# A change to a kernel

A Trainium2 kernel in Tile for eight cores. Each change is traced through the code before it is run; then its result is given, and at the end why.

## The inputs

From the reference program:

~~~python
kernel_name = 'mk_adj_ffn_d1_adj_r2_3ab2ab'
~~~

The reference program's inputs, by name, type and shape, before any split over the cores:

~~~text
x: bfloat16 [1354, 256]
adj: bfloat16 [1354, 1354]
L0_gnn_weight: bfloat16 [256, 256]
L0_gnn_bias: bfloat16 [256]
L0_ffn_router_w: bfloat16 [256, 8]
L0_ffn_router_b: bfloat16 [8]
L0_ffn_w1: bfloat16 [8, 256, 512]
L0_ffn_b1: bfloat16 [8, 512]
L0_ffn_wg: bfloat16 [8, 512, 512]
L0_ffn_bg: bfloat16 [8, 512]
L0_ffn_wv: bfloat16 [8, 512, 512]
L0_ffn_bv: bfloat16 [8, 512]
L0_ffn_w2: bfloat16 [8, 512, 256]
L0_ffn_b2: bfloat16 [8, 256]
~~~

## The kernel

This version passes the check below. Lines that stand in the diff are not repeated here, as marked.

~~~python
import numpy as np
import concourse.bass as bass
from concourse import mybir
from concourse.masks import make_identity
F32 = mybir.dt.float32
BF = mybir.dt.bfloat16
ALU = mybir.AluOpType
ACT = mybir.ActivationFunctionType
GROUPS = [list(range(8))]
NTOK = 1354
D = 256
H = 512
NB = 42
Q = NB // 3
BASE = NTOK - 8 * NB
DUP = 8 * 128 - BASE
KB = 8 * Q
OWN = 128 + NB
CORES = ("core_a", "core_b", "hbm")
def input_shard_spec():
    e3 = (CORES, None, None)
    e2 = (CORES, None)
    return {
        "L0_ffn_w1": e3,
        "L0_ffn_wg": e3,
        "L0_ffn_wv": e3,
        "L0_ffn_w2": e3,
        "L0_ffn_b1": e2,
        "L0_ffn_bg": e2,
        "L0_ffn_bv": e2,
    }
def kernel(tc, ins, outs):
    nc = tc.nc
    out = outs[0]
    x, adj = ins["x"], ins["adj"]
    W, gb = ins["L0_gnn_weight"], ins["L0_gnn_bias"]
    rw, rb = ins["L0_ffn_router_w"], ins["L0_ffn_router_b"]
    w1, wg, wv, w2 = (ins["L0_ffn_" + k] for k in ("w1", "wg", "wv", "w2"))
    b1, bg, bv, b2 = (ins["L0_ffn_" + k] for k in ("b1", "bg", "bv", "b2"))
    with (
        tc.sbuf_pool(name="sb", bufs=1) as sb,
        tc.tile_pool(name="work", bufs=2) as wk,
        tc.psum_pool(name="pmm", bufs=4) as pmm,
        tc.psum_pool(name="py", bufs=2) as py,
        tc.psum_pool(name="pm", bufs=2) as pm,
        tc.manual_schedule(
            engines={mybir.EngineType.PE, mybir.EngineType.Activation, mybir.EngineType.DVE, mybir.EngineType.Pool}
        ),
    ):
        def T(shape, dt, name):
            return sb.tile(shape, dt, name=name)
        V, A, G, PE = nc.vector, nc.scalar, nc.gpsimd, nc.tensor
        pid = nc.sync.partition_id()
        w1s = T([128, 2, H], BF, "w1s")
        A.dma_start(out=w1s[:], in_=w1[0].rearrange("(m p) c -> p m c", p=128))
        pida = nc.scalar.partition_id()
        PB = DUP // 3
        adjs = T([128, 11, OWN], BF, "adjs")
        xk = T([128, 11, D], BF, "xk")
        xA = T([128, D], BF, "xA")
        xB = T([NB, D], BF, "xB")
        Wb = T([128, 2, D], BF, "Wb")
# ... lines 63 to 72 stand in the diff
        G.dma_start(out=rbr[:], in_=rb[:].unsqueeze(0))
        G.memset(xk[0:PB, 8:11, :], 0.0)
        rowsA = adj[0:1024, :].rearrange("(k p) c -> p k c", p=128)
        rowsB = adj[BASE:NTOK, :].rearrange("(p f) c -> p f c", f=3)
        nc.sync.dma_start(out=adjs[:, 0:8, NB:OWN], in_=rowsA[:, :, bass.ds(pid * 128, 128)])
        A.dma_start(out=xB[:], in_=x[bass.ds(pida * NB + BASE, NB), :])
        A.dma_start(out=adjs[:, 0:8, 0:NB], in_=rowsA[:, :, bass.ds(pida * NB + BASE, NB)])
        nc.sync.dma_start(out=xA[:], in_=x[bass.ds(pid * 128, 128), :])
        nc.sync.dma_start(out=adjs[0:KB, 8:11, NB:OWN], in_=rowsB[:, :, bass.ds(pid * 128, 128)])
        A.dma_start(out=adjs[0:KB, 8:11, 0:NB], in_=rowsB[:, :, bass.ds(pida * NB + BASE, NB)])
        rowsX = x[0:1024, :].rearrange("(k p) c -> p k c", p=128)
        wgs = T([128, 4, H], BF, "wgs")
        rowsG = wg[0].rearrange("(m p) c -> p m c", p=128)
        nc.sync.dma_start(out=wgs[:, 0:2], in_=rowsG[:, 0:2])
        nc.sync.dma_start(out=wgs[:, 2:4], in_=rowsG[:, 2:4])
        nc.sync.dma_start(out=xk[:, 0:2, :], in_=rowsX[:, 0:2, :])
        late = []
        late.append(nc.sync.dma_start(out=xk[:, 2:4, :], in_=rowsX[:, 2:4, :]))
        late.append(nc.sync.dma_start(out=xk[:, 4:8, :], in_=rowsX[:, 4:8, :]))
        late.append(nc.sync.dma_start(out=xk[PB:KB, 8:11, :], in_=x[1024:NTOK, :].rearrange("(p f) c -> p f c", f=3)))
        wvs = T([128, 4, H], BF, "wvs")
        late.append(nc.sync.dma_start(out=wvs[:], in_=wv[0].rearrange("(m p) c -> p m c", p=128)))
        w2s = T([128, 4, D], BF, "w2s")
        late.append(nc.sync.dma_start(out=w2s[:], in_=w2[0].rearrange("(m p) c -> p m c", p=128)))
        warm = T([128, 512], BF, "warm")
        V.memset(warm[:], 0.0)
        sq0 = T([128, 1], F32, "sq0")
        V.memset(sq0[:], 1.0)
        epsc = T([128, 1], F32, "epsc")
        V.memset(epsc[:], 1e-5)
        ones = T([1, 128], BF, "ones")
        V.memset(ones[:], 1.0)
        onec = T([128, 2], BF, "onec")
        V.memset(onec[:], 1.0)
# ... lines 107 to 112 stand in the diff
        for e in range(8):
            V.memset(iota[:, e : e + 1], float(e))
        s_own = T([128, 2], F32, "s_own")
        s_all = T([128, 11], F32, "s_all")
        tTa0 = [T([128, 2, 8, 32], BF, "tTa00"), T([128, 2, 8, 32], BF, "tTa01")]
        tTa1 = T([128, 2, 8, 64], BF, "tTa1")
# ... lines 119 to 124 stand in the diff
            info = mybir.DependencyInfo(mybir.DependencyClass.Sync, mybir.DependencyReason.DATA)
            tc.add_manual_dep(dma.ins, first.ins.name, info, reason=why)
        def dummy(n):
            for _ in range(n):
                wp = pmm.tile([128, 512], F32, name="wp", tag="mm")
# ... lines 130 to 146 stand in the diff
                for k in range(k0, k1):
                    K = 128 if k < 8 else KB
                    oc = onec[:, 0:1] if k < 8 else onec[:, 1:2]
                    PE.matmul(deg[:, j : j + 1], adjs[:K, k, o : o + 128], oc[:K], start=(k == 0), stop=(k == 10))
            for m in range(2):
                PE.matmul(wm[:, m, :], ident[:], Wb[:, m, :], start=True, stop=False)
                PE.matmul(wm[:, m, :], mean_m[:], Wb[:, 0, :], start=False, stop=False)
# ... lines 154 to 172 stand in the diff
            for c, P, xt in ((1, NB, xB), (0, 128, xA)):
# ... lines 174 to 179 stand in the diff
            V.reciprocal(s_own[:], q[:, 2:4])
            n = cc.remote_dma_broadcast_einops(s_all[:, 0:8], s_own[:, 0:1], remote_sem=S[0], repeat="R p f -> S p (R f)")
            n += cc.remote_dma_broadcast_einops(
                s_all[0:KB, 8:11], s_own[:NB, 1:2], remote_sem=S[0], repeat="R (p f) o -> S (R p) (f o)", sizes={"f": 3, "o": 1}
            )
# ... lines 185 to 202 stand in the diff
                ws = (wgs, wvs)[i]
                if hs[0] == 0:
                    fps[i, m] = pmm.tile([128, 512], F32, name="ps", tag="mm")
                ps = fps[i, m]
                for h in hs:
                    PE.matmul(ps[:], w1T[:, h, m * 128 : m * 128 + 128], ws[:, h, :], start=(h == 0), stop=(h == 3))
                if eng is A:
                    A.copy(wc[i][:, m, :], ps[:])
                elif eng is V:
                    V.tensor_copy(wc[i][:, m, :], ps[:])
            bias = T([128, 8], F32, "bias")
            def biases(i):
                ws = (wgs, wvs)[i]
                for ft in range(4):
                    j = 4 * i + ft
                    for h in range(4):
                        PE.matmul(bps[:, j : j + 1], ws[:, h, ft * 128 : ft * 128 + 128], bcol[:, h : h + 1], start=(h == 0), stop=(h == 3))
            def bias_add(i):
# ... lines 221 to 228 stand in the diff
            def zmm(a, k, first, last):
                K = 128 if k < 8 else KB
                for m in range(2):
                    PE.matmul(zps[m][:, 0:OWN], xk[:K, k, m * 128 : m * 128 + 128], a[:K, k, :], start=first, stop=last)
            for k in range(11):
                K = 128 if k < 8 else KB
                if k % 4 == 0:
                    V.tensor_scalar(ahi[:K, k, :], adjs[:K, k, :], s_all[:K, k : k + 1], None, op0=ALU.mult)
                else:
                    A.activation(ahi[:K, k, :], adjs[:K, k, :], ACT.Copy, scale=s_all[:K, k : k + 1])
# ... lines 239 to 248 stand in the diff
            V.tensor_tensor(xb[0][:], xA[:], gbp, op=ALU.add)
            V.tensor_tensor(xb[1][:], xB[:], misc[:NB, 0:D], op=ALU.add)
            dsc = T([128, 2], F32, "dsc")
            A.sqrt(q[:, 4:6], deg[:, 0:2])
            V.reciprocal(dsc[:], q[:, 4:6])
            for m in range(2):
                A.copy(zhi[:, m, :], zps[m][:, 0:OWN])
                V.tensor_tensor(zlo[:, m, :], zps[m][:, 0:OWN], zhi[:, m, :], op=ALU.subtract)
            x1 = [T([128, D], F32, "x1A"), T([NB, D], F32, "x1B")]
            tT = [T([128, 2, 128], BF, "tT0"), T([128, 2, NB], BF, "tT1")]
            thi = [T([128, D], BF, "thiA"), T([NB, D], BF, "thiB")]
            mvs = []
            yps = []
            fold(0, 0, [3])
# ... lines 263 to 275 stand in the diff
                return st
            def aggr(c, P, st):
                mv = T([128, 2], F32, "mvs%d" % c)
                V.bn_aggr(mv[:P], st[:P])
                A.activation(q2[:P, 3 * c + 1 : 3 * c + 2], mv[:P, 1:2], ACT.Sqrt, bias=epsc[:P])
                mvs.append(mv)
            def norm(c, P):
                V.reciprocal(q2[:P, 3 * c + 2 : 3 * c + 3], q2[:P, 3 * c + 1 : 3 * c + 2])
                V.tensor_scalar(thi[c][:P], x1[c][:P], mvs[c][:P, 0:1], q2[:P, 3 * c + 2 : 3 * c + 3], op0=ALU.subtract, op1=ALU.mult)
            def move_cols(dst, src, copy):
                for m in range(2):
                    copy(dst[:, m, :].rearrange("q (p f) -> q f p", f=3), src[:, m, :].rearrange("q (f p) -> q f p", p=Q))
            def tpose_a():
                tps = pm.tile([128, 2, 128], BF, name="tps", tag="m")
                for m in range(2):
# ... lines 291 to 296 stand in the diff
            add_x(0, 128)
            A.copy(wc[0][:, 0, :], fps[0, 0][:])
            aggr(0, 128, bn(0, 128))
            fold(0, 1, [2, 3])
            fold(1, 0, [0, 1, 2, 3])
            add_x(1, NB)
            norm(0, 128)
            A.copy(wc[0][:, 1, :], fps[0, 1][:])
            stB = bn(1, NB)
            A.copy(wc[1][:, 0, :], fps[1, 0][:])
            tpose_a()
# ... lines 308 to 313 stand in the diff
            sl0 = T([128, 1], F32, "sl0")
            A.activation(sl0[:], q2[:, 1:2], ACT.Silu)
            V.tensor_copy(wc[1][:, 1, :], fps[1, 1][:])
# ... lines 317 to 363 stand in the diff
                V.max_index(ix[:P], mx[:P], sc[:P])
                ixf = wk.tile([128, 2], F32, name="ixf")
                G.tensor_copy(ixf[:P], ix[:P, 0:2])
                ex = wk.tile([128, 8], F32, name="ex")
                G.tensor_scalar(ex[:P], sc[:P], mx[:P, 0:1], None, op0=ALU.subtract)
                G.tensor_tensor(ex[:P], ebase[:P], ex[:P], op=ALU.pow)
                m1 = wk.tile([128, 8], F32, name="m1")
                m2 = wk.tile([128, 8], F32, name="m2")
                G.tensor_scalar(m1[:P], iota[:P], ixf[:P, 0:1], None, op0=ALU.is_equal)
                G.tensor_scalar(m2[:P], iota[:P], ixf[:P, 1:2], None, op0=ALU.is_equal)
                G.tensor_tensor(m1[:P], m1[:P], m2[:P], op=ALU.add)
                G.tensor_tensor(m1[:P], m1[:P], ex[:P], op=ALU.mult)
                return ex, m1
            def router_gate(c, P, ex, m1):
                sm = wk.tile([128, 2], F32, name="sm")
# ... lines 379 to 408 stand in the diff
                sg = wk.tile([128, 512], BF, name="sg")
                A.activation(sg[:, 0:N], gps[:, 0:N], ACT.Silu, bias=bias[:, ft : ft + 1])
                V.scalar_tensor_tensor(
                    gated[:, ft, :], vps[:, 0:N], bias[:, 4 + ft : 5 + ft], sg[:, 0:N], op0=ALU.add, op1=ALU.mult
                )
            def half(ps, w, ft, rhs, lo, hi):
                for m in range(2):
                    PE.matmul(ps[:, lo:hi], w[:, m, ft * 128 : ft * 128 + 128], rhs[:, m, :], start=(m == 0), stop=(m == 1))
            def hid(gated, rhs, N, ft):
                gps = pmm.tile([128, 512], F32, name="gps", tag="mm")
                vps = pmm.tile([128, 512], F32, name="vps", tag="mm")
                n = N // len(rhs)
                for ps, w in ((gps, wc[0]), (vps, wc[1])):
                    for i, t in enumerate(rhs):
                        half(ps, w, ft, t, i * n, i * n + n)
                gate(gated, gps, vps, N, ft)
            def hid_pair(gated, rhs, fts):
                ps = {(i, ft): pmm.tile([128, 512], F32, name="hp%d%d" % (i, ft), tag="mm") for ft in fts for i in range(2)}
                for h in range(2):
                    for i in range(2):
                        for ft in fts:
# ... lines 430 to 446 stand in the diff
            def a2a(dst, src, s):
# ... lines 448 to 471 stand in the diff
            n = a2a(yra[0:32], ysa[0][:, 0:2], S[4])
            hid(gt[1], rh[1], 512, 2)
# ... lines 474 to 518 stand in the diff
~~~

## The check

Each version is built for the chip and then run in the instruction-level simulator with its race detector on. The run must end, and the outputs must be finite and agree with the reference within bounds. A version can fail by a data race, a semaphore race, a deadlock, NaN or inf, wrong values, a read of memory that it has not written, or a refusal by the build. The simulator fills memory that was never written with NaN and refuses most reads of bytes that still belong to an earlier tile. Tile gives a tile its slot at its first write; tiles of one tag take their slots in the order in which the code first writes them, while other ready work may be reordered; a deadlock over slots is found when the kernel is built.

## Change 1, to the kernel above

~~~diff
--- before.py
+++ after.py
@@ -63,10 +63,13 @@
         G.dma_start(out=Wb[:], in_=W.rearrange("(m p) c -> p m c", p=128))
         ident = T([128, 128], BF, "ident")
         make_identity(nc, ident[:])
-        brow = T([12, 128], BF, "brow")
+        brow = T([14, 128], BF, "brow")
         G.dma_start(out=brow[0:4, :], in_=b1.rearrange("o (k p) -> (o k) p", p=128))
         G.dma_start(out=brow[4:8, :], in_=bg.rearrange("o (k p) -> (o k) p", p=128))
         G.dma_start(out=brow[8:12, :], in_=bv.rearrange("o (k p) -> (o k) p", p=128))
+        G.dma_start(out=brow[12:14, :], in_=gb.rearrange("(k p) -> k p", p=128))
+        rws = T([128, 2, 8], BF, "rws")
+        G.dma_start(out=rws[:], in_=rw.rearrange("(m p) c -> p m c", p=128))
         gbr = T([1, D], BF, "gbr")
         G.dma_start(out=gbr[:], in_=gb[:].unsqueeze(0))
         rbr = T([1, 8], BF, "rbr")
@@ -107,6 +110,8 @@
         V.memset(onec[0:PB, 1:2], 0.0)
         mean_m = T([128, 128], BF, "mean_m")
         V.memset(mean_m[:], -1.0 / D)
+        negm = T([128, 128], BF, "negm")
+        V.memset(negm[:], -1.0)
         ebase = T([128, 8], F32, "ebase")
         V.memset(ebase[:], float(np.e))
         iota = T([128, 8], F32, "iota")
@@ -119,6 +124,7 @@
         tTb = T([128, 2, 8, NB], BF, "tTb")
         yra = T([128, 8, D], BF, "yra")
         yrb = T([KB, 3, D], BF, "yrb")
+        GX = (T([128, 8], F32, "gxa"), T([KB, 3], F32, "gxb"))
         outa = T([128, 8, D], BF, "outa")
         outb = T([NB, 8, D], BF, "outb")
         def behind(dma, first, why):
@@ -130,17 +136,24 @@
                 PE.matmul(wp[:], warm[:, 0:128], warm[:], start=True, stop=True)
         with tc.collective(
             replica_groups=GROUPS,
-            shared_outs=[s_all[:, 0:8], s_all[0:KB, 8:11], tTa0[0][:], tTa0[1][:], tTa1[:], tTb[:], yra[:], yrb[:, 0:2], yrb[:, 2], outa[:], outb[:]],
-            sems=10,
+            shared_outs=[s_all[:, 0:8], s_all[0:KB, 8:11], tTa0[0][:], tTa0[1][:], tTa1[:], tTb[:], yra[0:64], yra[64:128], yrb[:, 0:2], yrb[:, 2], outa[0:64], outa[64:128], outb[:], GX[0][:], GX[1][:]],
+            sems=14,
         ) as cc:
             S = cc.sems
             SP_ = ((0, 128), (1, NB))
+            sel = T([NB, 3, 8, Q], BF, "sel")
+            G.tensor_copy(sel[:], ident[0:NB, 0:NB].rearrange("t (f p) -> t f p", f=3).unsqueeze(2).to_broadcast([NB, 3, 8, Q]))
             w1T = T([128, 4, D], BF, "w1T")
             dummy(5)
             tp = pmm.tile([128, 4, D], BF, name="tp", tag="mm")
             for h in range(4):
                 for m in range(2):
                     PE.transpose(tp[:, h, m * 128 : m * 128 + 128], w1s[:, m, h * 128 : h * 128 + 128], ident[:])
+            tpw = pmm.tile([128, 2, D], BF, name="tpw", tag="mm")
+            for k in range(2):
+                for m in range(2):
+                    PE.transpose(tpw[:, k, m * 128 : m * 128 + 128], Wb[:, m, k * 128 : k * 128 + 128], ident[:])
+            WT = T([128, 2, D], BF, "WT")
             wm = py.tile([128, 2, D], F32, name="wm", tag="y")
             deg = pm.tile([128, 512], F32, name="deg", tag="m")
             def degree(j, o, k0, k1):
@@ -154,19 +167,27 @@
                 PE.matmul(wm[:, m, :], mean_m[:], Wb[:, 1, :], start=False, stop=True)
                 if m == 0:
                     degree(0, NB, 0, 8)
-            dummy(2)
+            tpx = pmm.tile([128, 512], BF, name="tpx", tag="mm")
+            xTp = tpx[:, 0 : 2 * OWN].rearrange("q (m t) -> q m t", m=2)
+            for m in range(2):
+                PE.transpose(xTp[:, m, NB:OWN], xA[:, m * 128 : m * 128 + 128], ident[:])
+                PE.transpose(xTp[:, m, 0:NB], xB[:, m * 128 : m * 128 + 128], ident[:NB, :NB])
+            mp = tpx[:KB, 2 * OWN : 2 * OWN + 3 * NB]
+            for f in range(3):
+                PE.transpose(mp[:, f * NB : f * NB + NB], sel[:, f].rearrange("t e p -> t (e p)"), ident[:NB, :NB])
             degree(0, NB, 8, 11)
             degree(1, 0, 0, 11)
-            Whi = T([128, 2, D], BF, "Whi")
+            Wx = T([128, 2, D + 16], BF, "Wx")
+            Whi = Wx[:, :, 0:D]
             Wlo = T([128, 2, D], BF, "Wlo")
             A.sqrt(sq0[:], sq0[:])
-            A.copy(Whi[:], wm[:])
+            A.copy(WT[:], tpw[:])
+            A.copy(Whi, wm[:])
             V.tensor_copy(w1T[:], tp[:])
             misc = py.tile([128, 512], F32, name="misc", tag="y")
-            gbp, bps, bc_ps = misc[:, 0:D], misc[:, D : D + 8], misc[:, D + 8 : D + 20]
-            rbp = misc[:, D + 20 : D + 28]
-            sel = T([NB, 3, 8, Q], BF, "sel")
-            G.tensor_copy(sel[:], ident[0:NB, 0:NB].rearrange("t (p f) -> t f p", f=3).unsqueeze(2).to_broadcast([NB, 3, 8, Q]))
+            gbp, bps, bc_ps = misc[:, 0:D], misc[:, D : D + 8], misc[:, D + 8 : D + 22]
+            rbp, nsp, xrp = misc[:, 280:288], misc[:, 288:296], misc[:, 296:312].rearrange("p (c e) -> p c e", c=2)
+            wrp, mfp = misc[:, 312:328].rearrange("p (m e) -> p m e", m=2), misc[:, 328:336]
             mv1 = T([128, 2, 2], F32, "mv1")
             V.memset(mv1[:], 1.0)
             st1 = [wk.tile([128, 6], F32, name="st") for _ in range(2)]
@@ -174,6 +195,8 @@
                 V.bn_stats(st1[c][:P], xt[:])
             for c, P in SP_:
                 V.bn_aggr(mv1[:P, c, :], st1[c][:P])
+            xT = T([128, 2, OWN], BF, "xT")
+            V.tensor_copy(xT[:], xTp)
             q = T([128, 6], F32, "q")
             last = V.scalar_tensor_tensor(q[:, 0:2], mv1[:, :, 1], 1e-5, deg[:, 0:2], op0=ALU.add, op1=ALU.mult)
             A.sqrt(q[:, 2:4], q[:, 0:2])
@@ -185,18 +208,26 @@
             cc.wait_inc(S[0], n, acquire=[s_all[:, 0:8], s_all[0:KB, 8:11]])
             for d in late:
                 behind(d, last, "the exchange of s goes first on the DMA queues")
-            V.tensor_tensor(Wlo[:], wm[:], Whi[:], op=ALU.subtract)
-            PE.matmul(bc_ps, brow[:], ident[:12, :12], start=True, stop=True)
+            PE.matmul(bc_ps, brow[:], ident[:14, :14], start=True, stop=True)
             PE.matmul(gbp, ones[:], gbr[:], start=True, stop=True)
             PE.matmul(rbp, ones[:], rbr[:], start=True, stop=True)
-            bcol = T([128, 12], BF, "bcol")
+            for m in range(2):
+                for k in range(2):
+                    PE.matmul(wrp[:, m, :], WT[:, k, m * 128 : m * 128 + 128], rws[:, k, :], start=(k == 0), stop=(k == 1))
+            for k in range(2):
+                PE.matmul(nsp, negm[:], rws[:, k, :], start=(k == 0), stop=(k == 1))
+            bcol = T([128, 14], BF, "bcol")
             A.copy(bcol[:], bc_ps)
-            rbb = T([128, 8], F32, "rbb")
-            A.copy(rbb[:], rbp)
-            rws = T([128, 2, 8], BF, "rws")
-            G.dma_start(out=rws[:], in_=rw.rearrange("(m p) c -> p m c", p=128))
+            wr1 = T([128, 2, 2, 8], BF, "wr1")
+            A.copy(wr1[:, 0], wrp)
+            mask = T([KB, 3, NB], BF, "mask")
+            A.copy(mask[:].rearrange("q f t -> q (f t)"), mp)
+            gbb = T([128, 2, 128], BF, "gbb")
+            G.tensor_copy(gbb[:], bcol[:, 12:14].unsqueeze(2).to_broadcast([128, 2, 128]))
             b2s = T([8, D], BF, "b2s")
             G.dma_start(out=b2s[:], in_=b2[:, :])
+            V.tensor_tensor(wr1[:, 1], wrp, wr1[:, 0], op=ALU.subtract)
+            V.tensor_tensor(Wlo[:], wm[:], Whi, op=ALU.subtract)
             wc = [T([128, 2, H], BF, "wc0"), T([128, 2, H], BF, "wc1")]
             fps = {}
             def fold(i, m, hs, eng=None):
@@ -221,8 +252,18 @@
                 V.tensor_tensor(bias[:, 4 * i : 4 * i + 4], bps[:, 4 * i : 4 * i + 4], bcol[:, 4 + 4 * i : 8 + 4 * i], op=ALU.add)
             fold(0, 0, [0, 1])
             fold(0, 1, [0, 1])
+            for i in range(2):
+                for m in range(2):
+                    PE.matmul(mfp, mean_m[:], wr1[:, i, m, :], start=(i == 0 and m == 0), stop=(i == 1 and m == 1))
+            for c, o in ((0, NB), (1, 0)):
+                for i, (a, m) in enumerate(((xT, 0), (xT, 1), (gbb, 0), (gbb, 1))):
+                    w = a[:, m, o : o + 128] if a is xT else a[:, m, :]
+                    PE.matmul(xrp[:, c, :], w, rws[:, m, :], start=(i == 0), stop=(i == 3))
             biases(0)
             fold(0, 0, [2])
+            wrc = T([128, 2, 8], F32, "wrc")
+            small = T([128, 32], F32, "small")
+            rbb, ns8 = small[:, 0:8], small[:, 8:16]
             ahi = T([128, 11, OWN], BF, "ahi")
             alo = T([128, 11, OWN], BF, "alo")
             zps = [pmm.tile([128, 512], F32, name="zps%d" % m, tag="mm") for m in range(2)]
@@ -239,10 +280,17 @@
                 V.scalar_tensor_tensor(
                     alo[:K, k, :], adjs[:K, k, :], s_all[:K, k : k + 1], ahi[:K, k, :], op0=ALU.mult, op1=ALU.subtract
                 )
+                if k == 2:
+                    V.tensor_copy(wrc[:], wrp)
+                    V.tensor_tensor(wrc[:], wrc[:], mfp.unsqueeze(1).to_broadcast([128, 2, 8]), op=ALU.add)
+                if k == 4:
+                    V.tensor_copy(Wx[:, :, D : D + 8], wrc[:])
+                    V.tensor_tensor(Wx[:, :, D + 8 : D + 16], wrc[:], Wx[:, :, D : D + 8], op=ALU.subtract)
                 zmm(ahi, k, k == 0, False)
                 if k:
                     zmm(alo, k - 1, False, False)
             zmm(alo, 10, False, True)
+            A.copy(small[:], misc[:, 280:312])
             zhi = T([128, 2, OWN], BF, "zhi")
             zlo = T([128, 2, OWN], BF, "zlo")
             xb = [T([128, D], F32, "xbA"), T([NB, D], F32, "xbB")]
@@ -263,13 +311,15 @@
             for c, P in SP_:
                 o = (NB, 0)[c]
                 yp = pm.tile([128, 512], F32, name="yp", tag="m")
-                combos = [(zhi, Whi, 0), (zhi, Wlo, 0), (zhi, Whi, 1), (zhi, Wlo, 1), (zlo, Whi, 0), (zlo, Whi, 1)]
+                combos = [(zhi, Wx, 0), (zhi, Wlo, 0), (zhi, Wx, 1), (zhi, Wlo, 1), (zlo, Wx, 0), (zlo, Wx, 1)]
                 for i, (a, b, m) in enumerate(combos):
-                    PE.matmul(yp[:P, 0:D], a[:, m, o : o + P], b[:, m, :], start=(i == 0), stop=(i == 5))
+                    PE.matmul(yp[:P, 0 : b.shape[2]], a[:, m, o : o + P], b[:, m, :], start=(i == 0), stop=(i == 5))
                 yps.append(yp)
             q2 = T([128, 6], F32, "q2")
             def add_x(c, P):
                 V.scalar_tensor_tensor(x1[c][:P], yps[c][:P, 0:D], dsc[:P, c : c + 1], xb[c][:P], op0=ALU.mult, op1=ALU.add)
+                A.copy(zr[c][:P], yps[c][:P, D : D + 16])
+            zr = [T([128, 16], F32, "zrA"), T([128, 16], F32, "zrB")]
             def bn(c, P):
                 st = wk.tile([128, 6], F32, name="st2")
                 V.bn_stats(st[:P], x1[c][:P])
@@ -291,6 +341,20 @@
                     PE.transpose(tps[:, m, :], thi[0][:, m * 128 : m * 128 + 128], ident[:])
                 V.tensor_copy(tT[0][:, :, 0:32], tps[:, :, 0:32])
                 V.tensor_copy(tT[0][:, :, 32:128], tps[:, :, 32:128])
+            def tpose_b():
+                tps = pm.tile([128, 2, NB], BF, name="tpsb", tag="m")
+                for m in range(2):
+                    PE.transpose(tps[:, m, :], thi[1][:, m * 128 : m * 128 + 128], ident[:NB, :NB])
+                move_cols(tT[1], tps, V.tensor_copy)
+            def score(c, P):
+                sc = T([128, 8], F32, "sc%d" % c)
+                tm = T([128, 8], F32, "tm%d" % c)
+                d, mean, r = dsc[:P, c : c + 1], mvs[c][:P, 0:1], q2[:P, 3 * c + 2 : 3 * c + 3]
+                V.scalar_tensor_tensor(sc[:P], zr[c][:P, 0:8], d, small[:P, 16 + 8 * c : 24 + 8 * c], op0=ALU.mult, op1=ALU.add)
+                V.scalar_tensor_tensor(tm[:P], zr[c][:P, 8:16], d, sc[:P], op0=ALU.mult, op1=ALU.add)
+                V.scalar_tensor_tensor(sc[:P], ns8[:P], mean, tm[:P], op0=ALU.mult, op1=ALU.add)
+                V.scalar_tensor_tensor(sc[:P], sc[:P], r, rbb[:P], op0=ALU.mult, op1=ALU.add)
+                return sc
             def tsend(dst, src, s):
                 n = cc.remote_dma_broadcast_einops(dst[:], src, remote_sem=s, repeat="R p m t -> S p m R t")
                 cc.wait_inc(s, n, acquire=[dst[:]])
@@ -308,6 +372,7 @@
             tsend(tTa0[0], tT[0][:, :, 0:32], S[1])
             tsend(tTa0[1], tT[0][:, :, 32:64], S[9])
             tsend(tTa1, tT[0][:, :, 64:128], S[2])
+            scA = score(0, 128)
             fold(1, 1, [0, 1, 2, 3])
             biases(1)
             aggr(1, NB, stB)
@@ -317,47 +382,10 @@
             bias_add(0)
             bias_add(1)
             norm(1, NB)
-            gates = [T([128, 8], BF, "gA"), T([NB, 8], BF, "gB")]
-            gT = [T([8, 128], BF, "gTA"), T([8, NB], BF, "gTB")]
-            diagA = T([128, 8, 128], BF, "diagA")
-            gmat = T([KB, 3, NB], BF, "gmat")
-            def router_pool_a(c, P):
-                t32 = wk.tile([128, D], F32, name="t32")
-                G.tensor_scalar(t32[:P], x1[c][:P], mvs[c][:P, 0:1], q2[:P, 3 * c + 2 : 3 * c + 3], op0=ALU.subtract, op1=ALU.mult)
-                tlo = wk.tile([128, D], BF, name="tlo")
-                G.tensor_tensor(tlo[:P], t32[:P], thi[c][:P], op=ALU.subtract)
-                return tlo
-            def transposes():
-                tp = pm.tile([128, 1024], BF, name="tp_all", tag="m")
-                views = {}
-                at = 0
-                for name, src, P in (("t", thi[1], NB), ("loA", tloA, 128), ("loB", tloB, NB)):
-                    views[name] = tp[:, at : at + 2 * P].rearrange("q (m t) -> q m t", m=2)
-                    at += 2 * P
-                    for m in range(2):
-                        PE.transpose(views[name][:, m, :], src[:P, m * 128 : m * 128 + 128], ident[:P, :P])
-                mp = tp[:KB, at : at + 3 * NB].rearrange("q (f t) -> q f t", f=3)
-                for f in range(3):
-                    PE.transpose(mp[:, f, :], sel[:, f].rearrange("t e p -> t (e p)"), ident[:NB, :NB])
-                lo = [T([128, 2, 128], BF, "tTloA"), T([128, 2, NB], BF, "tTloB")]
-                move_cols(tT[1], views["t"], V.tensor_copy)
-                A.copy(lo[0][:], views["loA"])
-                move_cols(lo[1], views["loB"], A.copy)
-                mask = T([KB, 3, NB], BF, "mask")
-                for f in range(3):
-                    V.tensor_copy(mask[:, f].rearrange("q (g p) -> q g p", p=Q), mp[:, f].rearrange("q (p g) -> q g p", g=3))
-                emask = T([KB, 8], F32, "emask")
-                V.tensor_reduce(emask[:], ident[0:KB, 0:KB].rearrange("q (e p) -> q e p", p=Q), axis=mybir.AxisListType.X, op=ALU.add)
-                return lo, mask, emask
-            def scores(lo):
-                sp = pm.tile([128, 512], F32, name="sp", tag="m")
-                for c, P in SP_:
-                    for i, (a, m) in enumerate([(tT[c], 0), (tT[c], 1), (lo[c], 0), (lo[c], 1)]):
-                        PE.matmul(sp[:P, 8 * c : 8 * c + 8], a[:, m, :], rws[:, m, :], start=(i == 0), stop=(i == 3))
-                return [top2(c, P, sp[:P, 8 * c : 8 * c + 8]) for c, P in SP_]
-            def top2(c, P, sp):
-                sc = wk.tile([128, 8], F32, name="sc")
-                V.tensor_tensor(sc[:P], sp, rbb[:P], op=ALU.add)
+            gates = [T([128, 8], F32, "gA"), T([NB, 8], F32, "gB")]
+            gbf = [T([128, 8], BF, "gbA"), T([NB, 8], BF, "gbB")]
+            gxa, gxb = GX
+            def top2(c, P, sc):
                 mx = wk.tile([128, 8], F32, name="mx")
                 V.max(mx[:P], sc[:P])
                 ix = wk.tile([128, 8], mybir.dt.uint32, name="ix")
@@ -379,30 +407,31 @@
                 V.tensor_reduce(sm[:P, 0:1], ex[:P], axis=mybir.AxisListType.X, op=ALU.add)
                 V.reciprocal(sm[:P, 1:2], sm[:P, 0:1])
                 V.tensor_scalar(gates[c][:P], m1[:P], sm[:P, 1:2], None, op0=ALU.mult)
+                G.tensor_copy(gbf[c][:P], gates[c][:P])
                 if c == 0:
-                    G.tensor_tensor(
-                        diagA[:],
-                        ident[:].unsqueeze(1).to_broadcast([128, 8, 128]),
-                        gates[0][:].unsqueeze(2).to_broadcast([128, 8, 128]),
-                        op=ALU.mult,
-                    )
-            def gate_mats(mask, emask):
+                    n = 0
+                    for lo, hi, f, col in ((0, 32, 2, 0), (32, 64, 2, 2), (64, 128, 4, 4)):
+                        n += cc.remote_dma_broadcast_einops(
+                            gxa[:, col : col + f], gates[0][lo:hi], remote_sem=S[10], rearrange="R (p f) S -> S (R p) f", sizes={"f": f}
+                        )
+                    cc.wait_inc(S[10], n, acquire=[gxa[:]])
+                else:
+                    n = cc.remote_dma_broadcast_einops(gxb[:], gates[1][:], remote_sem=S[11], rearrange="R (f p) S -> S (R p) f", sizes={"f": 3})
+                    cc.wait_inc(S[11], n, acquire=[gxb[:]])
+            x1g = [T([128, D], F32, "x1gA"), T([NB, D], F32, "x1gB")]
+            def gate_b2():
                 gp = pm.tile([128, 512], F32, name="gp", tag="m")
-                gA, gB = gp[:8, 32:160], gp[:8, 160 : 160 + NB]
-                gq = gp[:KB, 0:24].rearrange("q (f e) -> q f e", f=3)
-                PE.matmul(gA, gates[0][:], ident[:], start=True, stop=True)
-                PE.matmul(gB, gates[1][:], ident[:NB, :NB], start=True, stop=True)
-                for f in range(3):
-                    PE.matmul(gq[:, f, :], sel[:, f].rearrange("t e p -> t (e p)"), gates[1][:], start=True, stop=True)
-                V.tensor_copy(gT[0][:], gA)
-                V.tensor_copy(gT[1][:].rearrange("e (f p) -> e f p", p=Q), gB.rearrange("e (p f) -> e f p", f=3))
-                gm = T([KB, 3, 8], F32, "gm")
-                V.tensor_tensor(gm[:], gq, emask[:].unsqueeze(1).to_broadcast([KB, 3, 8]), op=ALU.mult)
-                gc = T([KB, 3], F32, "gc")
-                V.tensor_reduce(gc[:], gm[:], axis=mybir.AxisListType.X, op=ALU.add)
-                G.tensor_tensor(gmat[:], mask[:], gc[:].unsqueeze(2).to_broadcast([KB, 3, NB]), op=ALU.mult)
-            tloA = router_pool_a(0, 128)
-            tloB = router_pool_a(1, NB)
+                gT = T([8, OWN], BF, "gT")
+                PE.matmul(gp[:8, 0:128], gbf[0][:], ident[:], start=True, stop=True)
+                PE.matmul(gp[:8, 128:OWN], gbf[1][:], ident[:NB, :NB], start=True, stop=True)
+                V.tensor_copy(gT[:], gp[:8, 0:OWN])
+                return gT
+            def add_b2(gT):
+                bp = pm.tile([128, 2, D], F32, name="bp", tag="m")
+                PE.matmul(bp[:, 0, :], gT[:, 0:128], b2s[:], start=True, stop=True)
+                PE.matmul(bp[:NB, 1, :], gT[:, 128:OWN], b2s[:], start=True, stop=True)
+                for c, P in SP_:
+                    V.tensor_tensor(x1g[c][:P], x1[c][:P], bp[:P, c, :], op=ALU.add)
             ysa = [T([128, 4, D], BF, "ysa0"), T([128, 4, D], BF, "ysa1")]
             ysb = T([KB, 3, D], BF, "ysb")
             def gate(gated, gps, vps, N, ft):
@@ -430,17 +459,21 @@
                             half(ps[i, ft], wc[i], ft, rhs[h], 256 * h, 256 * h + 256)
                 for ft in fts:
                     gate(gated, ps[0, ft], ps[1, ft], 512, ft)
-            def ymm(cols, dst, eng):
+            def evac(dst, yp, g, eng):
+                if eng is A:
+                    return A.activation(dst, yp, ACT.Copy, scale=g)
+                return V.tensor_scalar(dst, yp, g, None, op0=ALU.mult)
+            def ymm(cols, dst, eng, g):
                 yp = py.tile([128, D], F32, name="yps", tag="y")
                 for ft in range(4):
                     PE.matmul(yp[:], cols(ft), w2s[:, ft, :], start=(ft == 0), stop=(ft == 3))
-                return (A.copy if eng is A else V.tensor_copy)(dst, yp[:])
+                return evac(dst, yp[:], g, eng)
             gt = [T([128, 4, 512], BF, "gt0"), T([128, 4, 512], BF, "gt1"), T([128, 4, 8 * NB], BF, "gt2")]
             rh = [[t[:].rearrange("p m r t -> p m (r t)") for t in ts] for ts in (tTa0, [tTa1], [tTb])]
             def ya(g, f, eng):
                 lo, st = (256 * (f // 2) + f % 2, 2) if g == 0 else (f, 4)
                 hi = lo + 127 * st + 1
-                ymm(lambda ft: gt[g][:, ft, lo:hi:st], ysa[g][:, f, :], eng)
+                ymm(lambda ft: gt[g][:, ft, lo:hi:st], ysa[g][:, f, :], eng, gxa[:, 4 * g + f : 4 * g + f + 1])
             def yb_part(yp, f, fts):
                 for ft in fts:
                     PE.matmul(yp[:KB, 0:D], gt[2][:, ft, f : 8 * NB : 3], w2s[:, ft, :], start=(ft == 0), stop=(ft == 3))
@@ -448,24 +481,27 @@
                 return cc.remote_dma_broadcast_einops(dst, src, remote_sem=s, rearrange="R (S p) f d -> S (p f) R d")
             resA = T([128, D], BF, "resA")
             resB = T([NB, D], BF, "resB")
-            def finish(cp, c, P, res, dst, s):
-                done = V.tensor_tensor(res[:], cp[:P, 0:D], x1[c][:P], op=ALU.add)
-                n = cc.remote_dma_broadcast_einops(dst[:], res[:], remote_sem=s, repeat="R p d -> S p R d")
-                cc.wait_inc(s, n, acquire=[dst[:]])
-                return done
-            def combine_a():
-                cp = pm.tile([128, 512], F32, name="cp", tag="m")
-                PE.matmul(cp[:, 0:D], gT[0][:], b2s[:], start=True, stop=False)
-                for e in range(8):
-                    PE.matmul(cp[:, 0:D], diagA[:, e, :], yra[:, e, :], start=False, stop=(e == 7))
-                finish(cp, 0, 128, resA, outa, S[7])
+            def finish(res, dst, s):
+                n = cc.remote_dma_broadcast_einops(dst, res, remote_sem=s, repeat="R p d -> S p R d")
+                cc.wait_inc(s, n, acquire=[dst])
+            u4, u2, u1 = T([128, 4, D], BF, "u4"), T([128, 2, D], BF, "u2"), T([128, D], BF, "u1")
+            def combine_a(lo, hi, s):
+                p = slice(lo, hi)
+                V.tensor_tensor(u4[p], yra[p, 0:4], yra[p, 4:8], op=ALU.add)
+                V.tensor_tensor(u2[p], u4[p, 0:2], u4[p, 2:4], op=ALU.add)
+                V.tensor_tensor(u1[p], u2[p, 0], u2[p, 1], op=ALU.add)
+                V.tensor_tensor(resA[p], u1[p], x1g[0][p], op=ALU.add)
+                finish(resA[p], outa[p], s)
             hid_pair(gt[0], rh[0], (0, 1))
+            rA = top2(0, 128, scA)
+            rB = top2(1, NB, score(1, NB))
             hid(gt[0], rh[0], 512, 2)
-            lo, mask, emask = transposes()
+            tpose_b()
             tsend(tTb, tT[1][:], S[3])
             hid(gt[0], rh[0], 512, 3)
-            ra, rb_ = scores(lo)
+            router_gate(0, 128, *rA)
             hid(gt[1], rh[1], 512, 0)
+            router_gate(1, NB, *rB)
             ya(0, 0, A)
             hid(gt[1], rh[1], 512, 1)
             ya(0, 1, A)
@@ -474,45 +510,46 @@
             ya(0, 2, A)
             ya(0, 3, A)
             n += a2a(yra[32:64], ysa[0][:, 2:4], S[4])
-            router_gate(0, 128, *ra)
+            cc.wait_inc(S[4], n, acquire=[yra[0:64]])
+            gT = gate_b2()
             hid(gt[1], rh[1], 512, 3)
             hid(gt[2], rh[2], 8 * NB, 0)
-            router_gate(1, NB, *rb_)
+            add_b2(gT)
             ya(1, 0, A)
             ya(1, 1, A)
             ya(1, 2, A)
             ya(1, 3, A)
-            n += a2a(yra[64:128], ysa[1][:], S[4])
-            cc.wait_inc(S[4], n, acquire=[yra[:]])
-            gate_mats(mask, emask)
+            n = a2a(yra[64:128], ysa[1][:], S[12])
+            cc.wait_inc(S[12], n, acquire=[yra[64:128]])
+            combine_a(0, 64, S[7])
             hid(gt[2], rh[2], 8 * NB, 1)
             hid(gt[2], rh[2], 8 * NB, 2)
-            combine_a()
             hid(gt[2], rh[2], 8 * NB, 3)
             yp = [py.tile([128, D], F32, name="ypb%d" % f, tag="y") for f in range(2)]
             yb_part(yp[0], 0, (0, 1, 2))
             yb_part(yp[1], 1, (0, 1, 2))
             yb_part(yp[0], 0, (3,))
-            A.copy(ysb[:, 0, :], yp[0][:KB])
+            evac(ysb[:, 0, :], yp[0][:KB], gxb[:, 0:1], A)
             yb_part(yp[1], 1, (3,))
-            V.tensor_copy(ysb[:, 1, :], yp[1][:KB])
+            evac(ysb[:, 1, :], yp[1][:KB], gxb[:, 1:2], V)
+            combine_a(64, 128, S[13])
             n = cc.remote_dma_broadcast_einops(yrb[:, 0:2], ysb[:, 0:2], remote_sem=S[5], rearrange="R (S p) f d -> S (R p) f d")
             cc.wait_inc(S[5], n, acquire=[yrb[:, 0:2]])
             yp2 = pm.tile([128, 512], F32, name="ypb2", tag="m")
             yb_part(yp2, 2, range(4))
-            last_y = A.copy(ysb[:, 2, :], yp2[:KB, 0:D])
+            last_y = evac(ysb[:, 2, :], yp2[:KB, 0:D], gxb[:, 2:3], A)
             n = cc.remote_dma_broadcast_einops(yrb[:, 2], ysb[:, 2], remote_sem=S[6], rearrange="R (S p) d -> S (R p) d")
             cc.wait_inc(S[6], n, acquire=[yrb[:, 2]])
             cp = pm.tile([128, 512], F32, name="cpb", tag="m")
-            PE.matmul(cp[:NB, 0:D], gT[1][:], b2s[:], start=True, stop=False)
             for f in range(3):
-                PE.matmul(cp[:NB, 0:D], gmat[:, f, :], yrb[:, f, :], start=False, stop=(f == 2))
-            last = finish(cp, 1, NB, resB, outb, S[8])
+                PE.matmul(cp[:NB, 0:D], mask[:, f, :], yrb[:, f, :], start=(f == 0), stop=(f == 2))
+            last = V.tensor_tensor(resB[:], cp[:NB, 0:D], x1g[1][:], op=ALU.add)
+            finish(resB[:], outb[:], S[8])
         why = "the last exchanges go first on the DMA queues"
-        d = nc.sync.dma_start(out=out[0:512, :].rearrange("(r p) d -> p r d", p=128), in_=outa[:, 0:4])
+        rowsO = out[0:1024, :].rearrange("(r p) d -> p r d", p=128)
+        nc.sync.dma_start(out=rowsO[0:64], in_=outa[0:64])
+        d = nc.sync.dma_start(out=rowsO[64:128, 0:7], in_=outa[64:128, 0:7])
         behind(d, last_y, why)
-        d = nc.scalar.dma_start(out=out[896:BASE, :], in_=outa[0 : BASE - 896, 7, :])
+        d = nc.scalar.dma_start(out=out[960:BASE, :], in_=outa[64 : BASE - 896, 7, :])
         behind(d, last_y, why)
-        d = nc.sync.dma_start(out=out[512:896, :].rearrange("(r p) d -> p r d", p=128), in_=outa[:, 4:7])
-        behind(d, last, why)
         nc.scalar.dma_start(out=out[BASE:NTOK, :].rearrange("(r b) d -> b r d", b=NB), in_=outb[:])
~~~

### Trace

1. The diff, in order, with NB=42, Q=14, BASE=1018, KB=112, OWN=170.
 - `brow` grows to 14 rows with `gb` in rows 12:14; the `rws` load moves earlier; `negm` is new.
 - `GX` holds gxa [128,8] and gxb [112,3], F32. `shared_outs` is split by partition and `sems=14`.
 - `sel` moves up and changes to "(f p)". `tpw` and `tpx` take tag "mm" in place of `dummy(2)`. `Whi` becomes a view of `Wx`.
 - The `misc` bank gains wrp, nsp, xrp and mfp.
 - Scores now come from extra `yp` columns (`zr`, `small`, `score`). The router transposes, `diagA` and `gmat` go.
 - Gates are exchanged on S[10] and S[11], and expert outputs are scaled at `evac`. b2 goes into `x1g`.
 - `combine_a` becomes VectorE adds in two halves (S[7], S[13]); the a2a is split (S[4], S[12]); the output DMAs are recut.

2. Columns of `misc`: gbp 0:256, bps 256:264, bc_ps 264:278, rbp 280:288, nsp 288:296, xrp 296:312, wrp 312:328, mfp 328:336. None overlap. `A.copy(small[:], misc[:, 280:312])` reads rbp, nsp and xrp. Each is a 128-partition output (`ones` is [1,128], `negm` is [128,128], and `xT[:, m, o:o+128]` is 42:170 or 0:128). All bytes are written.

3. Could one `start=True` in this bank spoil another group? The Trainium skill's PSUM page says such a matmul clears the bits of the whole bank over the quadrants written, but not the data, so only an open group suffers. PE issues each wrp group (2 matmuls), nsp (2), mfp (4), xrp (4 each) and bps group (4) consecutively. `fold` between them writes "mm" banks. No group is open when another starts in `misc`.

4. `yp` uses widths 272, 256, 272, 256, 272, 272. The first, `(zhi, Wx, 0)`, starts all 272 columns; `Wlo` adds only to 0:256; the last, `(zlo, Wx, 1)`, covers everything. `Wx[:, :, D:D+16]` is written on VectorE at k==4, before the `yp` matmuls. `zr` is bound after `def add_x` but before `add_x(0, 128)`, so the name exists.

5. Is the score algebra right? `tpw[c,k,r]` = W[r,128k+c], so wrp[r] sums W[r,c]·rw[c]. mfp adds -1/256 of the hi and lo parts, matching the mean fold in `wm`. Thus zr·dsc + (x+gb)·rw equals x1·rw; `ns8` is minus the sum of rw; `(x1·rw + ns8*mean)*r + rbb` is the normalised score. `wrc` is kept as hi and lo, so precision is close to fp32.

6. `tpx`: xTp takes columns 0:340 and mp 340:466 of 512. Transpose starts are 42, 0, 212, 170, 340, 382, 424, all even, with counts 128 or 42. The skill's PSUM page warns that 2-byte transposes write whole words; with even starts and even counts each pair is an aligned word.

7. Tag "mm", 4 slots. Five wp, then tp, tpw, tpx, fps00, fps01, zps0, zps1. The eight wanted after the wp tiles reuse finished ones: zps0 and zps1 need tpw and tpx (or their equals) released. tpw is read by `A.copy(WT[:], tpw[:])`; tpx by the `xT` copy on VectorE and the `mask` copy on ScalarE. Could `mask` wait on something behind zps in PE order? Before it on ScalarE are `bcol` and `wr1[:, 0]`, waiting on bc_ps and wrp, which PE issues before zmm. `wr1[:, 1]` on VectorE then feeds mfp. No cycle appears.

8. Tag "m", 2 slots: deg, yp0, yp1, tps, tpsb, gp, bp, yp2, cpb. tps needs yp0's readers, `add_x(0)` and the zr[0] copy, which precede `tpose_a`. tpsb needs yp1's readers, in `add_x(1, NB)`. gp needs the tT copies; bp needs `move_cols`; yp2 needs the gT copy; cpb needs the x1g adds. Each is earlier in its engine's order. Tag "y": wm, then misc, then yps. wm's last reader is now the moved `Wlo`; misc's printed ones are bcol, wr1, small, wrc, xb and bias_add, all before the first `ymm`.

9. Token order for A. `ya(0,f)` takes columns 256*(f//2)+f%2 step 2: row (r,p) is token 32*(f//2)+2p+f%2. gxa columns 0:2 come from gates rows 0:32 as (p f), f=2; columns 2:4 from 32:64. f=3 gives token 32+2p+1 both ways. For g=1, token 64+4p+f sits in column 4+f. All agree.

10. Token order for B. `move_cols` puts token f*14+p at column 3p+f, so `gt[2][:, ft, f:336:3]` row (r,p) is token f*14+p. gxb by "R (f p) S -> S (R p) f" is the same token. `mask[(e,p),f,t]` = sel[t,f,e,p] = ident[t,14f+p]. Scores are now in natural order, so gT needs no permutation. The old "(p f)" in `sel` matched permuted gates; the change is consistent.

11. Do the gates' exchanges step partitions in a later dimension of the SBUF source? The skill's DMA page warns of that. The helper's lowering is not printed; `s_own[:NB, 1:2]` with "R (p f) o -> S (R p) (f o)" makes the same kind of regrouping, so the helper has to handle it. No printed line decides it further.

12. Semaphores: S[0] to S[13] each have one purpose and one wait. S[4] sums its two sends and waits with `yra[0:64]`; S[12] sends `yra[64:128]` with a fresh n; S[10] sums three; S[11], S[7] and S[13] one each. Every acquire names a region in `shared_outs`.

13. Could evacuation hang? ScalarE's `ya(0,0)` needs gxa, thus every core's `router_gate(0)`. That needs GpSimd's ex and m1 and VectorE work issued before `hid(gt[1], rh[1], 512, 0)`. Those depend on earlier ScalarE work only. The later waits of `combine_a(0, 64)` and `(64, 128)` follow the sends they need on every core.

14. Operands: GpSimd copies `gbb` from bcol and `gbf` from gates, both SBUF. Each new VectorE op has at most one PSUM input. `combine_a` starts every operand at the same partition, 0 or 64. ex and m1 live for rA and rB together: two slots in `wk`, as needed. `evac` uses F32 [P,1] scales of 128 or 112 rows.

15. Outputs: `rowsO[0:64]` covers all r for p<64; `rowsO[64:128, 0:7]` the rest through r=6; 960:1018 is 58 rows from `outa[64:122, 7]`; B covers 1018:1354. No overlap and no gap. The dropped `behind` only ordered queues; the data wait comes from the acquire of `outa[0:64]`, `outa[64:128]` and `outb`.

16. Values: gates are F32, and scaled outputs round to BF16. With two experts per token, the other terms of u4, u2 and u1 are zero, so little is added by BF16 sums.

17. Nothing found leads to a failure. The riskiest new access is the read of gxa by `evac`, closed by `cc.wait_inc(S[10], n, acquire=[gxa[:]])`; the permutation of B is closed by the new `sel`. The forecast is a pass, with the unseen exchange helper the main doubt.

Verdict before the run: it passes the check (chance of passing: 82 in 100).

### Result

The version passed the check.

## Why change 1 passed

A near version deadlocked:

~~~text
concourse.bass_interp.DeadlockException: Deadlock detected!
Tile tps_480 (needed by I-481, InstMatmult from kernel.py::339) is waiting for a slot of tag 'm' of pool 'pm' (bufs=2); all of that tag's slots are held by yp_444, yp_451.
If the tiles on a line above must be live at the same time, raise bufs= for their tag or give some of them another tag.
Core 0, ins I-482, InstMatmult from kernel.py::339 deadlocked waiting for instruction I-481, InstMatmult from kernel.py::339 to start in instruction I-482
Core 0, ins I-483, InstTensorCopy from kernel.py::340 deadlocked waiting for instruction I-481, InstMatmult from kernel.py::339 to complete in instruction I-483
[cut]
~~~

From that version to this one:

~~~diff
--- before.py
+++ after.py
@@ -319,4 +319,6 @@
             def add_x(c, P):
                 V.scalar_tensor_tensor(x1[c][:P], yps[c][:P, 0:D], dsc[:P, c : c + 1], xb[c][:P], op0=ALU.mult, op1=ALU.add)
+                A.copy(zr[c][:P], yps[c][:P, D : D + 16])
+            zr = [T([128, 16], F32, "zrA"), T([128, 16], F32, "zrB")]
             def bn(c, P):
                 st = wk.tile([128, 6], F32, name="st2")
@@ -349,6 +351,6 @@
                 tm = T([128, 8], F32, "tm%d" % c)
                 d, mean, r = dsc[:P, c : c + 1], mvs[c][:P, 0:1], q2[:P, 3 * c + 2 : 3 * c + 3]
-                V.scalar_tensor_tensor(sc[:P], yps[c][:P, D : D + 8], d, small[:P, 16 + 8 * c : 24 + 8 * c], op0=ALU.mult, op1=ALU.add)
-                V.scalar_tensor_tensor(tm[:P], yps[c][:P, D + 8 : D + 16], d, sc[:P], op0=ALU.mult, op1=ALU.add)
+                V.scalar_tensor_tensor(sc[:P], zr[c][:P, 0:8], d, small[:P, 16 + 8 * c : 24 + 8 * c], op0=ALU.mult, op1=ALU.add)
+                V.scalar_tensor_tensor(tm[:P], zr[c][:P, 8:16], d, sc[:P], op0=ALU.mult, op1=ALU.add)
                 V.scalar_tensor_tensor(sc[:P], ns8[:P], mean, tm[:P], op0=ALU.mult, op1=ALU.add)
                 V.scalar_tensor_tensor(sc[:P], sc[:P], r, rbb[:P], op0=ALU.mult, op1=ALU.add)
~~~

The tightest place is tag "m" of pool `pm`, with two slots, at the moment `tpose_a` first writes `tps`. By then `yp` of A and `yp` of B hold both slots, so one must have had its last read before then.

The change makes each `yp` carry 16 router columns, which `score` needs later. The line that keeps the slots free is `A.copy(zr[c][:P], yps[c][:P, D : D + 16])` inside `add_x`. Both `add_x` calls stand before `tpose_a()`, so every reader of both tiles is issued earlier, and `score` reads `zr` in SBUF.

In the near version `score` read `yps[c][:P, D : D + 8]` and `yps[c][:P, D + 8 : D + 16]` directly. `scA = score(0, 128)` stands after `tpose_a()`, and its VectorE reads queue behind the copies out of `tps`. Those copies wait for the transposes, the transposes wait for a slot, and the slot waits for `score`.

The message shows this: `tps_480` waits while `yp_444` and `yp_451` hold the tag, and I-483, an InstTensorCopy (likely the first `tT[0]` copy), waits for I-481. The rule is in the message and in Tile's slot rule: a slot is reused only after the older tile's last access.

On a chip. No chip run of this version is shown, and a pass in the simulator leaves that open.

The trace in hindsight. The forecast was right. Step 8 decided it: `tps` needs `add_x(0)` "and the zr[0] copy, which precede `tpose_a`", the point on which the near version deadlocked.

Step 7 is false in "The eight wanted after the wp tiles": its own list, tp, tpw, tpx, fps00, fps01, zps0, zps1, has seven. The slot conclusion still holds, since with four slots zps0 and zps1 follow tpw and tpx.

Step 11 rested on the unprinted exchange helper. The pass settles, for the simulator, that the gates arrive in the right order. It also settles the doubts of steps 7 and 13 about a hang, and the score algebra of step 5 within the check's bounds.

To carry over. When a change makes a later step read extra columns of a PSUM tile, list that tile's last reader against the next tiles of its tag. If the reader queues on an engine behind work that needs one of those tiles, all slots can be held in a cycle; copying the columns out first, as here, avoids it, and so can issuing the reader ahead of that work or, as the message says, raising `bufs=` or giving some of the tiles another tag.
